# A change to a kernel

A Trainium2 kernel in raw Bass. Each change is traced through the code before it is run; then its result is given, and at the end why.

## The inputs

From the reference program:

~~~python
kernel_name = 'mk_adj_ffn_d4_adj_r2_8b2232'
~~~

The reference program's inputs, by name, type and shape:

~~~text
x: float32 [64, 128, 128]
adj: float32 [64, 128, 128]
L0_gnn_W_rel: float32 [128, 128]
L0_gnn_b_rel: float32 [128]
L0_gnn_W_root: float32 [128, 128]
L0_gnn_ln_gamma: float32 [128]
L0_gnn_ln_beta: float32 [128]
L0_ffn_U_i: float32 [128, 128]
L0_ffn_V_i: float32 [128, 128]
L0_ffn_b_i: float32 [128]
L0_ffn_U_f: float32 [128, 128]
L0_ffn_V_f: float32 [128, 128]
L0_ffn_b_f: float32 [128]
L0_ffn_U_c: float32 [128, 128]
L0_ffn_V_c: float32 [128, 128]
L0_ffn_b_c: float32 [128]
L0_ffn_U_o: float32 [128, 128]
L0_ffn_V_o: float32 [128, 128]
L0_ffn_b_o: float32 [128]
L1_gnn_weight: float32 [256, 128]
L1_gnn_bias: float32 [128]
L1_ffn_Wr: float32 [128, 8]
L1_ffn_br: float32 [8]
L1_ffn_W1: float32 [8, 128, 256]
L1_ffn_b1: float32 [8, 256]
L1_ffn_W2: float32 [8, 256, 128]
L1_ffn_b2: float32 [8, 128]
L1_ffn_gamma: float32 [128]
L1_ffn_beta: float32 [128]
L2_gnn_Wq: float32 [128, 128]
L2_gnn_Wk: float32 [128, 128]
L2_gnn_Wv: float32 [128, 128]
L2_gnn_Wo: float32 [128, 128]
L2_gnn_bo: float32 [128]
L2_ffn_Wr: float32 [128, 8]
L2_ffn_W1s: float32 [128, 512]
L2_ffn_b1s: float32 [512]
L2_ffn_W2s: float32 [512, 128]
L2_ffn_b2s: float32 [128]
L2_ffn_W1p: float32 [8, 128, 512]
L2_ffn_b1p: float32 [8, 512]
L2_ffn_W2p: float32 [8, 512, 128]
L2_ffn_b2p: float32 [8, 128]
L3_gnn_weight: float32 [128, 128]
L3_gnn_bias: float32 [128]
L3_ffn_router_w: float32 [32, 128]
L3_ffn_router_b: float32 [32]
L3_ffn_W1: float32 [32, 128, 32]
L3_ffn_b1: float32 [32, 32]
L3_ffn_W2: float32 [32, 32, 128]
L3_ffn_b2: float32 [32, 128]
~~~

## The kernel

This version passes the check below. Parts that the changes do not touch are left out, as marked.

~~~python
import concourse.bass as bass
from concourse import mybir
from contextlib import ExitStack
FP32 = mybir.dt.float32
INT32 = mybir.dt.int32
UINT32 = mybir.dt.uint32
ALU = mybir.AluOpType
ACT = mybir.ActivationFunctionType
AX = mybir.AxisListType
P = 128
B, T, H = 64, 128, 128
G = 4
NG = B // G
GW = G * T
# ... lines 15 to 21 left out
HP = 32
# ... lines 23 to 26 left out
E3, F3 = 32, 32
C3 = E3 * F3 // P
EC3 = E3 // C3
SPARSITY = 0.01
# ... lines 31 to 53 left out
def unrolled(n, parts):
    in_turn(n, [(lag, lambda i, emit=emit: emit(i, i % 2, i // 2)) for lag, emit in parts])
def reused(eng, sem, i, lag, per=1):
    if isinstance(i, int) and i < lag:
        return
    eng.wait_ge(sem, (i - (lag - 1)) * per)
def program(nc, a, out):
    ctx = ExitStack()
    with ctx:
# ... lines 63 to 68 left out
        def lb(name, shape, dt=FP32):
            return layers[0].enter_context(nc.sbuf_tensor(name, shape, dt))
# ... lines 71 to 76 left out
        def sems(phase, names):
            release()
            held.extend(nc.alloc_semaphore(name=f"{phase}_{n}") for n in names.split())
            return type("Signals", (), dict(zip(names.split(), held)))
        X = sb("X", [P, B * H])
        AT = sb("AT", [P, B * T])
        FEAT = sb("FEAT", [P, B * T])
        AUX = sb("AUX", [P, B * T + B])
        EXP = sb("EXP", [P, 6144])
        BANKS = ctx.enter_context(nc.psum_tensor("BANKS", [P, 8, 512], FP32))
        PS = [BANKS[:, k, :] for k in range(8)]
        ident = sb("ident", [P, P])
        ones = sb("ones", [P, P])
# ... lines 90 to 93 left out
        STATS = sb("STATS", [P, 2, G, 6])
        MV = sb("MV", [P, 2, G, 2])
        RS = sb("RS", [P, 2, 5, G])
        STATSB = sb("STATSB", [P, 2, G, 6])
        MVB = sb("MVB", [P, 2, G, 2])
        RSB = sb("RSB", [P, 2, 2, G])
        WA = sb("WA", [P, 2, GW])
        WB = sb("WB", [P, 2, GW])
        WC = sb("WC", [P, 2, GW])
        WD = sb("WD", [P, 2, GW])
        WC2 = sb("WC2", [P, 2, GW])
        WF = sb("WF", [P, 2, GW])
        WE = sb("WE", [P, 2, GW])
        GATES = sb("GATES", [P, 2, B])
        POS = sb("POS", [P, 2, B], INT32)
        def cols(t, i, w=GW, at=0, n=None):
            n = w if n is None else n
            return t[:, i * w + at:i * w + at + n] if isinstance(i, int) else t[:, bass.ds(i * w + at, n)]
        def tile(t, k):
            return t[:, k * T:(k + 1) * T]
# ... lines 114 to 118 left out
        def column(v):
            return v.rearrange("(p a) -> p a", a=1)
# ... lines 121 to 143 left out
        def transpose4(pe, ps, src, s_done):
            for k in range(G):
                last = pe.transpose(tile(ps, k), tile(src, k), ident[:])
            last.then_inc(s_done, 1)
# ... lines 148 to 186 left out
                def stats(i, par, half):
                    wait_apart(v, (s.in0, s.in1)[par], 32 * half + 32)
                    statistics(v, i, par, STATS, MV, s.raw, s.mv)
# ... lines 190 to 202 left out
                def norm2(i, par, half):
                    v.wait_ge(s.rstd2, i + 1)
                    reused(v, s.x_ps, i, 2)
                    normalise(v, i, par, WE, MVB, RSB, 1, s.xn2)
# ... lines 207 to 221 left out
                def dev2(i, par, half):
                    inverse_deviation(pool, i, par, MVB, RSB, s.mv2, s.var2, s.rstd2)
# ... lines 224 to 249 left out
                def back(i, par, half):
                    pe.wait_ge(s.relu, i + 1)
                    reused(pe, s.x2, i, 1)
                    transpose4(pe, PS[4], WD[:, par], s.back)
                def xT(i, par, half):
                    pe.wait_ge(s.xn2, i + 1)
                    reused(pe, s.xT, i, 1)
                    transpose4(pe, PS[5], WE[:, par], s.x_ps)
# ... lines 258 to 272 left out
                def relu(i, par, half):
                    act.wait_ge(s.conv, i + 1)
                    reused(act, s.back, i, 2)
                    act.activation(WD[:, par], PS[3], ACT.Relu, bias=W["b0"][:]).then_inc(s.relu, 1)
                def xT(i, par, half):
                    act.wait_ge(s.x_ps, i + 1)
                    dst = FEAT_v[:, G * i:G * i + G, :] if isinstance(i, int) else FEAT_v[:, bass.ds(i * G, G), :]
                    act.copy(dst, PS[5].rearrange("p (b t) -> p b t", b=G)).then_inc(s.xT, 1)
# ... lines 281 to 304 left out
            def _(pool):
                pool.memset(HS[:, 0:B], 0.0).then_inc(s.zero, 1)
                pool.memset(cell[:, 1, :], 0.0).then_inc(s.zero, 1)
# ... lines 308 to 396 left out
                def dev(i, par, half):
                    inverse_deviation(pool, i, par, MV, RS, s.mv, s.var, s.rstd)
                def dev2(i, par, half):
                    inverse_deviation(pool, i, par, MVB, RSB, s.mv2, s.var2, s.rstd2)
# ... lines 401 to 420 left out
                def norm(i, par, half):
                    v.wait_ge(s.rstd, i + 1)
                    reused(v, s.x_ps, i, 2)
                    normalise(v, i, par, WA, MV, RS, 1, s.xn)
# ... lines 425 to 533 left out
            def _(pool):
                pool.iota(PIDX1[:], [[0, 1]], base=0, channel_multiplier=1, allow_small_or_imprecise_dtypes=True
                          ).then_inc(s.pidx, 1)
# ... lines 537 to 704 left out
                def stats(i):
                    v.wait_ge(s.z, i + 1)
                    v.bn_stats(STATSB[:, i % 2, 0, :], Z1[:, i % 4, :]).then_inc(s.raw, 1)
# ... lines 708 to 710 left out
                def norm(i):
                    v.scalar_tensor_tensor(D1[:, i % 2, 0:H], Z1[:, i % 4, :], MVB[:, i % 2, 0, 0:1], gam[:], ALU.subtract, ALU.mult
                                           ).then_inc(s.n, 1)
# ... lines 714 to 748 left out
                def dev(i, par, half):
                    inverse_deviation(pool, i, par, MV, RS, s.mv, s.var, s.rstd)
# ... lines 751 to 760 left out
                def stats(i, par, half):
                    statistics(v, i, par, STATS, MV, s.raw, s.mv)
# ... lines 763 to 801 left out
        NEGMAX = lb("NEGMAX", [P, 2, HEADS])
# ... lines 803 to 903 left out
                def add(i, par, half):
                    v.wait_ge(s.y, i + 1)
                    v.tensor_tensor(cols(X, i, H), cols(X, i, H), PS[4][:, 0:H], ALU.add).then_inc(s.x1, 1)
# ... lines 907 to 918 left out
        MR = lb("MR", [P, 4, G, E2])
        MS = lb("MS", [P, E2])
        CAR = lb("CAR", [P, 4, E2])
# ... lines 922 to 930 left out
        R_SEND = 7
# ... lines 932 to 941 left out
        sent2 = nc.dram_tensor("scratch_sent2", (ROWS2, ROW2), FP32, kind="Internal").ap()
# ... lines 943 to 946 left out
        with nc.Block() as block:
# ... lines 948 to 963 left out
            def _(pool):
# ... lines 965 to 970 left out
                pool.affine_select(out=UPPER[:], in_=ones[:], compare_op=ALU.is_gt, fill=0.0, base=0,
                                   pattern=[[1, P]], channel_multiplier=-1).then_inc(s.ctab, 1)
                def dev(i):
                    inverse_deviation(pool, i, i % 2, MV, RS, s.mv, s.var, s.rstd)
                def send(i):
# ... lines 976 to 986 left out
            def _(pe):
# ... lines 988 to 993 left out
                def logits(i):
# ... lines 995 to 999 left out
                def up(i):
# ... lines 1001 to 1007 left out
                def down(i):
# ... lines 1009 to 1015 left out
                def rank(i):
# ... lines 1017 to 1020 left out
                    dst = PS[6][:, 0:G * E2]
                    pe.matmul(dst, UPPER[:], MR[:, i % 4].rearrange("p g e -> p (g e)"), start=True, stop=False, skip_group_check=True)
                    for k in range(G - 1):
                        rest = MR[:, i % 4, k, :].unsqueeze(1).to_broadcast([P, G - 1 - k, E2])
                        pe.matmul(PS[6][:, (k + 1) * E2:G * E2].rearrange("p (g e) -> p g e", e=E2), ones[:], rest,
                                  start=False, stop=False, skip_group_check=True)
                    before = CAR[:, i % 4, :].unsqueeze(1).to_broadcast([P, G, E2])
# ... lines 1028 to 1033 left out
            def _(act):
# ... lines 1035 to 1039 left out
                def twin(i):
                    act.wait_ge(s.xn, i + 1)
                    act.copy(OUTBOX[:, i % R_SEND, 1, :, 0:H], OUTBOX[:, i % R_SEND, 0, :, 0:H]).then_inc(s.twin, 1)
                def gelu(i):
# ... lines 1044 to 1046 left out
                    for c in range(C2):
                        act.wait_ge(s.h_ps, i * C2 + c + 1)
                        act.activation(HSH[:, i % 2, c * GW:(c + 1) * GW], PS[2 + c % 2], ACT.Gelu,
                                       bias=b1_2[:, c:c + 1]).then_inc(s.gelu, 1)
# ... lines 1051 to 1055 left out
            def _(v):
                def stats(i):
                    statistics(v, i, i % 2, STATS, MV, s.raw, s.mv)
                def norm(i):
                    slot, par = i % R_SEND, i % 2
# ... lines 1061 to 1068 left out
                def top(i):
# ... lines 1070 to 1082 left out
                def choice(i):
                    par, ring = i % 2, i % 4
# ... lines 1085 to 1099 left out
                def place(i):
# ... lines 1101 to 1109 left out
                def add(i):
                    v.wait_ge(s.y, i + 1)
                    v.tensor_tensor(cols(X, i), cols(X, i), PS[4 + i % 2], ALU.add).then_inc(s.add, 1)
# ... lines 1113 to 1131 left out
        BT = room(4096, C2 * NT2).rearrange("p (c t) -> p c t", c=C2)
# ... lines 1133 to 1143 left out
        with nc.Block() as block:
            @block.gpsimd
            def _(pool):
# ... lines 1147 to 1150 left out
                pool.affine_select(out=TRI[:], in_=TRI[:], compare_op=ALU.is_ge, fill=0.0, base=0,
                                   pattern=[[1, E2], [-1, E2]], channel_multiplier=0).then_inc(s.tri, 1)
                def send(t):
# ... lines 1154 to 1160 left out
            def _(sp):
                def load(t):
# ... lines 1163 to 1179 left out
            def _(pe):
# ... lines 1181 to 1186 left out
                def turn(t):
# ... lines 1188 to 1190 left out
                def up(t):
# ... lines 1192 to 1198 left out
                def down(t):
# ... lines 1200 to 1211 left out
            def _(act):
                def gelu(t):
                    act.wait_ge(s.h_ps, t + 1)
                    reused(act, s.y_ps, t, R_H)
                    for c in range(C2):
                        last = act.activation(tile(HR[:, t % R_H], c), tile(PS[2 + t % 2], c), ACT.Gelu,
                                              bias=BT[:, c, t:t + 1])
# ... lines 1219 to 1222 left out
            def _(v):
# ... lines 1224 to 1236 left out
                v.tensor_tensor(GE, TT.unsqueeze(2).to_broadcast([P, NT2, E2]), CUM[:].unsqueeze(1).to_broadcast([P, NT2, E2]),
                                ALU.is_ge).then_inc(s.ge, 1)
                v.wait_ge(s.ge, 1)
                v.reduce_sum(TOE, GE, AX.X).then_inc(s.sel, 1)
                v.tensor_tensor(PRP, GE, NTF[:].unsqueeze(1).to_broadcast([P, NT2, E2]), ALU.mult).then_inc(s.prp, 1)
                v.wait_ge(s.prp, 1)
                v.reduce_sum(PREV, PRP, AX.X).then_inc(s.prv, 1)
                v.wait_ge(s.sel, 1)
                v.tensor_scalar(EOF[:], TOE, float(E2 - 1), None, ALU.min).then_inc(s.ex, 1)
                v.wait_ge(s.prv, 1)
                v.tensor_tensor(DD, TT, PREV, ALU.subtract).then_inc(s.dd, 1)
                v.wait_ge(s.ex, 1)
                v.tensor_scalar(ONEH, EOF[:], PIDX[:, 0:1], None, ALU.is_equal).then_inc(s.oneh, 1)
                v.tensor_copy(EOFI[:], EOF[:]).then_inc(s.ex, 1)
                v.wait_ge(s.dd, 1)
                v.tensor_scalar(DD, DD, float(P), None, ALU.mult).then_inc(s.dd, 1)
                v.wait_ge(s.dd, 2)
                v.scalar_tensor_tensor(ROWF, TOE, float(CAP2), DD, ALU.mult, ALU.add).then_inc(s.row, 1)
                v.wait_ge(s.ex, 2)
                v.wait_ge(s.row, 1)
                v.tensor_copy(ROWI[:], ROWF).then_inc(s.tab, 1)
                v.wait_ge(load_e2, 4 * 16)
                v.tensor_tensor(B2BC[:], B2BC[:], B2SH[:].unsqueeze(1).to_broadcast([P, E2, H]), ALU.add).then_inc(s.b2, 1)
                v.wait_ge(s.bb, 1)
                v.tensor_copy(BT[:, 0:2, :], PS[6].rearrange("p (c t) -> p c t", c=2)[:, :, 0:NT2])
                v.tensor_copy(BT[:, 2:4, :], PS[7].rearrange("p (c t) -> p c t", c=2)[:, :, 0:NT2]).then_inc(s.bt, 1)
                def xT(t):
                    v.wait_ge(s.t_ps, t + 1)
                    reused(v, s.h_ps, t, 3)
                    v.tensor_copy(XTI[:, t % 3, :], PS[t % 2][:, 0:P]).then_inc(s.xT, 1)
                def result(t):
                    e = v.value_load(EOFI[0:1, t:t + 1], min_val=0, max_val=E2 - 1)
                    v.wait_ge(s.y_ps, t + 1)
                    if t >= R_OUT:
                        v.wait_ge(s_out[t % R_OUT], 16 * (t // R_OUT))
                    v.tensor_tensor(YO[:, t % R_OUT, :], PS[4 + t % 2][:, 0:H],
                                    B2BC[:].rearrange("p e d -> p (e d)")[:, bass.ds(e * H, H)], ALU.add).then_inc(s.y, 1)
# ... lines 1274 to 1287 stand in the diff
        LG3 = lb("LG3", [P, 2, G, E3])
# ... lines 1289 to 1393 stand in the diff
                            b = G * i + k
                            x = cols(X, b, H)
                            last = v.scalar_tensor_tensor(x, GOT[:, i % 3, n, k * H:(k + 1) * H], GATES[:, n, b:b + 1], x,
# ... lines 1397 to 1418 stand in the diff
                    wait_apart(v, s.lg, i + 1)
                    for k in range(G):
                        last = v.max(TOP3[:, par, k, :], LG3[:, par, k, :])
                    last.then_inc(s.top, 1)
                    wait_apart(v, s.top, i + 1)
# ... lines 1424 to 1534 stand in the diff
    import numpy as np
    import concourse.bacc as bacc
    from concourse.bass_utils import run_bass_kernel_spmd
    nc = bacc.Bacc("TRN2", target_bir_lowering=False, num_devices=1)
    arrays, aps = {}, {}
    for name, value in inputs.items():
        v = np.ascontiguousarray(value)
        arrays["in_" + name] = v
        aps[name] = nc.dram_tensor("in_" + name, v.shape, mybir.dt.from_np(v.dtype), kind="ExternalInput").ap()
    for name in ("Wq", "Wk", "Wv", "Wo"):
        wt = np.ascontiguousarray(np.asarray(inputs["L2_gnn_" + name]).T)
        arrays[f"in_L2_gnn_{name}_T"] = wt
        aps[f"L2_gnn_{name}_T"] = nc.dram_tensor(f"in_L2_gnn_{name}_T", wt.shape, FP32, kind="ExternalInput").ap()
    for name, shape in (("L2_ffn_b1s", (C2, P)), ("L3_ffn_router_w", (E3, H))):
        wt = np.ascontiguousarray(np.asarray(inputs[name]).reshape(shape).T)
        arrays[f"in_{name}_T"] = wt
        aps[f"{name}_T"] = nc.dram_tensor(f"in_{name}_T", wt.shape, FP32, kind="ExternalInput").ap()
    out = nc.dram_tensor("out_x", (B, T, H), FP32, kind="ExternalOutput").ap()
    program(nc, aps, out)
    return run_bass_kernel_spmd(nc, [arrays], core_ids=[0]).results[0]["out_x"]
~~~

## The check

Each version is built for the chip and then run in the instruction-level simulator with its race detector on. The run must end, and the outputs must be finite and agree with the reference within bounds. A version can fail by a data race, a semaphore race, a deadlock, NaN or inf, wrong values, a read of memory that it has not written, or a refusal by the build. The simulator fills memory that was never written with NaN and refuses most reads of bytes that still belong to an earlier tile. The race detector takes semaphore waits and drains, with what follows from them, as order. Queue order serves between TensorE's matmuls and transposes, except in the row-tile case below; on another engine it does not order a compute instruction's write after an earlier compute instruction's read, whatever the distance. It also counts as data races, when nothing orders them, two engines on one PSUM bank and 32-partition quadrant, reads included; two matmuls from different row tiles of one tiling mode into one bank and quadrant; and two Pool instructions in which different Q7 cores both read or both write the same 16 partitions, the cores being counted from each operand's start partition. A wait on an engine's compute instruction covers its earlier compute instructions. Most reads of SBUF or PSUM bytes last written under another tensor's name are refused, padding included.

## Change 1, to the kernel above

~~~diff
--- before.py
+++ after.py
@@ -1274,14 +1274,15 @@
                 v.wait_ge(s.b2, 1)
                 in_turn(NT2, [(0, xT), (2, result)])
         layer()
-        s = sems("l3", "w raw mv var rstd xn x_ps xT sw_ps sw conv relu back x1 raw2 mv2 var2 rstd2 xn2 f_ps f keep "
-                       "lg_ps lg top idx idf hot hT_ps hot_T pos neg dw dws g1 g2 got0 got1 got2 half used")
+        s = sems("l3", "w raw mv var rstd xn x_ps xT sw_ps sw conv x1 raw2 mv2 var2 rstd2 nb xn2 ids twin f_ps f "
+                       "lg_ps lg top idx idf hot ms car rk rb pp pf pos neg posw dw dws g1 ctab got0 got1 got2 half used blank "
+                       "sent0 sent1 sent2 sent3 sent4 sent5 sent6")
         s_got = (s.got0, s.got1, s.got2)
         GOT = EXP[:, 0:3 * 2 * GW].rearrange("p (a n k) -> p a n k", a=3, n=2)
         dw = lb("dw", [H, H])
         dwn = lb("dwn", [H, H])
         w3 = lb("w3", [H, H])
-        b3g = lb("b3g", [H, 1])
+        b3row = lb("b3row", [1, H])
         rw3 = lb("rw3", [H, E3])
         rb3 = lb("rb3", [P, E3])
         iota32 = lb("iota32", [P, E3])
@@ -1289,105 +1290,160 @@
         TOP3 = lb("TOP3", [P, 2, G, 8])
         IDX3 = lb("IDX3", [P, 2, G, 8], UINT32)
         IDXG3 = lb("IDXG3", [P, 2, G, 8])
-        HOT = lb("HOT", [P, 2, G, E3])
-        HOT_T = AUX[0:E3, 0:B * T]
+        HOT = lb("HOT", [P, 4, G, E3])
+        CAR3 = lb("CAR3", [P, 4, E3])
+        MS3 = lb("MS3", [P, E3])
+        RB3 = lb("RB3", [P, G, E3])
+        PP3 = lb("PP3", [P, G, E3])
+        PF3 = lb("PF3", [P, 2, G])
+        EBASE3 = lb("EBASE3", [P, G, E3])
+        UPPER3 = lb("UPPER3", [P, P])
+        POS3 = lb("POS3", [P, B], INT32)
+        IDS3 = lb("IDS3", [P, B], INT32)
         b2_3 = lb("b2_3", [E3, H])
-        NONE = -1e30
+        b1_3 = lb("b1_3", [E3, F3])
+        CAP3 = B * T + P
+        ROWS3 = E3 * CAP3 + E3 * P
+        ROW3 = H + 3
+        NONE3 = lb("NONE3", [P, H + 2 + 2 * E3])
+        sent3 = nc.dram_tensor("scratch_sent3", (ROWS3, ROW3), FP32, kind="Internal").ap()
+        made3 = nc.dram_tensor("scratch_made3", (B * T + 2 * E3 * P, H), FP32, kind="Internal").ap()
+        R_SEND3 = 7
+        s_sent3 = (s.sent0, s.sent1, s.sent2, s.sent3, s.sent4, s.sent5, s.sent6)
+        OUTBOX3 = FEAT[:, 0:R_SEND3 * G * ROW3].rearrange("p (a k w) -> p a k w", a=R_SEND3, k=G)
+        OUTBOX3_I = FEAT[:, 0:R_SEND3 * G * ROW3].bitcast(INT32).rearrange("p (a k w) -> p a k w", a=R_SEND3, k=G)
+        W1_3 = EXP[:, 3072:3072 + E3 * F3]
+        load_e3 = ctx.enter_context(nc.semaphore("load_e3"))
         with nc.Block() as block:
             @block.sync
             def _(sp):
                 sp.dma_start(w3[:], a["L3_gnn_weight"]).then_inc(s.w, 16)
-                sp.dma_start(b3g[:], column(a["L3_gnn_bias"])).then_inc(s.w, 16)
+                sp.dma_start(b3row[:], a["L3_gnn_bias"].rearrange("(o h) -> o h", o=1)).then_inc(s.w, 16)
                 sp.dma_start(rw3[:], a["L3_ffn_router_w_T"]).then_inc(s.w, 16)
                 sp.dma_start(rb3[:], a["L3_ffn_router_b"].partition_broadcast(P)).then_inc(s.w, 16)
-                sp.dma_start(b2_3[:], a["L3_ffn_b2"]).then_inc(s.w, 16)
                 def fetch(i):
                     reused(sp, s.used, i, 3)
                     for n in range(2):
                         rows = made2[n * B * T + i * GW:n * B * T + (i + 1) * GW, :].rearrange("(k p) h -> p k h", k=G)
                         sp.dma_start(GOT[:, i % 3, n, :].rearrange("p (k h) -> p k h", k=G), rows).then_inc(s_got[i % 3], 16)
-                in_turn(NG, [(0, fetch)])
+                def later(i):
+                    if i == 0:
+                        sp.dma_start(b2_3[:], a["L3_ffn_b2"]).then_inc(load_e3, 16)
+                        sp.dma_start(b1_3[:], a["L3_ffn_b1"]).then_inc(load_e3, 16)
+                        sp.dma_start(W1_3.rearrange("p (e f) -> p e f", e=E3), a["L3_ffn_W1"].rearrange("e d f -> d e f")
+                                     ).then_inc(load_e3, 16)
+                        sp.wait_ge(s.ctab, 3)
+                        for k in range(E3):
+                            sp.dma_start(sent3[E3 * CAP3 + k * P:E3 * CAP3 + (k + 1) * P, :], NONE3[:, E3 + k:E3 + k + ROW3]
+                                         ).then_inc(s.blank, 16)
+                in_turn(NG, [(0, fetch), (2, later)])
+                sp.wait_ge(s.blank, 1 + E3 * 16)
             @block.gpsimd
             def _(pool):
                 pool.iota(iota32[:], [[1, E3]], base=0, channel_multiplier=0, allow_small_or_imprecise_dtypes=True
                           ).then_inc(s.g1, 1)
-                def dev(i, par, half):
-                    inverse_deviation(pool, i, par, MV, RS, s.mv, s.var, s.rstd)
-                def dev2(i, par, half):
-                    inverse_deviation(pool, i, par, MVB, RSB, s.mv2, s.var2, s.rstd2)
-                def keep(i, par, half):
-                    pool.wait_ge(s.f, i + 1)
-                    pool.tensor_copy(cols(FEAT, i), WF[:, par]).then_inc(s.keep, 1)
-                unrolled(NG, [(1, dev), (3, dev2), (5, keep)])
+                pool.iota(EBASE3[:], [[0, G], [CAP3, E3]], base=0, channel_multiplier=0, allow_small_or_imprecise_dtypes=True)
+                pool.iota(IDS3[:], [[T, B]], base=0, channel_multiplier=1)
+                pool.memset(NONE3[:], 0.0).then_inc(s.blank, 1)
+                pool.memset(CAR3[:, 0, :], 0.0).then_inc(s.ctab, 1)
+                pool.affine_select(out=UPPER3[:], in_=ones[:], compare_op=ALU.is_gt, fill=0.0, base=0,
+                                   pattern=[[1, P]], channel_multiplier=-1).then_inc(s.ctab, 1)
+                pool.wait_ge(s.blank, 1)
+                pool.iota(NONE3[:, H + 2:H + 2 + 2 * E3].bitcast(INT32), [[P, 2 * E3]], base=B * T, channel_multiplier=1
+                          ).then_inc(s.ctab, 1)
+                def dev(i):
+                    inverse_deviation(pool, i, i % 2, MV, RS, s.mv, s.var, s.rstd)
+                def dev2(i):
+                    inverse_deviation(pool, i, i % 2, MVB, RSB, s.mv2, s.var2, s.rstd2)
+                def send(i):
+                    pool.wait_ge(s.pos, i + 1)
+                    pool.wait_ge(s.twin, i + 1)
+                    for k in range(G):
+                        b = G * i + k
+                        pool.indirect_dma_start(out=sent3, out_offset=bass.IndirectOffsetOnAxis(ap=POS3[:, b:b + 1], axis=0),
+                                                in_=OUTBOX3[:, i % R_SEND3, k, :], in_offset=None).then_inc(s_sent3[i % R_SEND3], 16)
+                in_turn(NG, [(0, dev), (2, dev2), (6, send)])
+                for r in range(R_SEND3):
+                    pool.wait_ge(s_sent3[r], G * 16 * len(range(r, NG, R_SEND3)))
             @block.tensor
             def _(pe):
-                def xT(i, par, half):
+                def xT(i):
                     pe.wait_ge(s.xn, i + 1)
                     reused(pe, s.xT, i, 1)
-                    transpose4(pe, PS[0], WA[:, par], s.x_ps)
-                def support(i, par, half):
+                    transpose4(pe, PS[0], WA[:, i % 2], s.x_ps)
+                def support(i):
                     pe.wait_ge(s.xT, i + 1)
                     reused(pe, s.sw, i, 1)
                     for k in range(G):
-                        last = pe.matmul(tile(PS[1], k), tile(WB[:, par], k), dw[:], start=True, stop=True)
+                        last = pe.matmul(tile(PS[1], k), tile(WB[:, i % 2], k), dw[:], start=True, stop=True)
                     last.then_inc(s.sw_ps, 1)
-                def conv(i, par, half):
+                def conv(i):
+                    bank = PS[2 + i % 2]
+                    reused(pe, s.x1, i, 2)
+                    pe.matmul(bank.rearrange("p (g h) -> p g h", g=G), ones[0:1, :], b3row[:].unsqueeze(1).to_broadcast([1, G, H]),
+                              start=True, stop=False, skip_group_check=True)
                     pe.wait_ge(s.sw, i + 1)
-                    reused(pe, s.relu, i, 1)
-                    for k in range(G):
-                        last = pe.matmul(tile(PS[2], k), tile(WC2[:, par], k), cols(AT, i, GW, k * T, T),
-                                         start=True, stop=True)
+                    for k in range(G):
+                        last = pe.matmul(tile(bank, k), cols(AT, i, GW, k * T, T), tile(WC2[:, i % 2], k),
+                                         start=False, stop=(k == G - 1), skip_group_check=True)
                     last.then_inc(s.conv, 1)
-                def back(i, par, half):
-                    pe.wait_ge(s.relu, i + 1)
-                    reused(pe, s.x1, i, 1)
-                    transpose4(pe, PS[3], WD[:, par], s.back)
-                def feat(i, par, half):
+                def feat(i):
                     pe.wait_ge(s.xn2, i + 1)
                     reused(pe, s.f, i, 1)
-                    transpose4(pe, PS[4], WE[:, par], s.f_ps)
-                def logits(i, par, half):
+                    for k in range(G):
+                        last = pe.transpose(tile(PS[4], k), tile(WE[:, i % 2], k), ident[:])
+                    last.then_inc(s.f_ps, 1)
+                def logits(i):
                     pe.wait_ge(s.f, i + 1)
                     reused(pe, s.lg, i, 1)
                     for k in range(G):
-                        last = pe.matmul(PS[5][:, k * E3:(k + 1) * E3], tile(WF[:, par], k), rw3[:], start=True, stop=True)
+                        last = pe.matmul(PS[5][:, k * E3:(k + 1) * E3], tile(WF[:, i % 2], k), rw3[:], start=True, stop=True)
                     last.then_inc(s.lg_ps, 1)
-                def hot(i, par, half):
+                def rank(i):
                     pe.wait_ge(s.hot, i + 1)
-                    reused(pe, s.hot_T, i, 1)
-                    for k in range(G):
-                        last = pe.transpose(PS[6][0:E3, k * T:(k + 1) * T], HOT[:, par, k, :], ident[:])
-                    last.then_inc(s.hT_ps, 1)
-                pe.wait_ge(s.w, 5 * 16)
+                    if i:
+                        pe.wait_ge(s.car, i)
+                        pe.wait_ge(s.rb, i)
+                    dst = PS[6][:, 0:G * E3]
+                    pe.matmul(dst, UPPER3[:], HOT[:, i % 4].rearrange("p g e -> p (g e)"), start=True, stop=False, skip_group_check=True)
+                    for k in range(G - 1):
+                        rest = HOT[:, i % 4, k, :].unsqueeze(1).to_broadcast([P, G - 1 - k, E3])
+                        pe.matmul(PS[6][:, (k + 1) * E3:G * E3].rearrange("p (g e) -> p g e", e=E3), ones[:], rest,
+                                  start=False, stop=False, skip_group_check=True)
+                    before = CAR3[:, i % 4, :].unsqueeze(1).to_broadcast([P, G, E3])
+                    pe.matmul(dst.rearrange("p (g e) -> p g e", e=E3), ones[:], before,
+                              start=False, stop=True, skip_group_check=True).then_inc(s.rk, 1)
+                pe.wait_ge(s.w, 4 * 16)
                 pe.wait_ge(s.dws, 1)
-                pipelined(pe, NG, [(2, conv), (1, xT), (4, logits), (1, support), (2, back), (3, feat), (5, hot)])
+                pe.wait_ge(s.ctab, 2)
+                in_turn(NG, [(2, conv), (1, xT), (5, rank), (4, logits), (1, support), (3, feat)])
             @block.scalar
             def _(act):
-                def xT(i, par, half):
+                def xT(i):
                     act.wait_ge(s.x_ps, i + 1)
                     reused(act, s.sw_ps, i, 2)
-                    act.copy(WB[:, par], PS[0]).then_inc(s.xT, 1)
-                def support(i, par, half):
+                    act.copy(WB[:, i % 2], PS[0]).then_inc(s.xT, 1)
+                def support(i):
                     act.wait_ge(s.sw_ps, i + 1)
                     reused(act, s.conv, i, 2)
-                    act.copy(WC2[:, par], PS[1]).then_inc(s.sw, 1)
-                def relu(i, par, half):
-                    act.wait_ge(s.conv, i + 1)
-                    reused(act, s.back, i, 2)
-                    act.activation(WD[:, par], PS[2], ACT.Relu, bias=b3g[:]).then_inc(s.relu, 1)
-                def feat(i, par, half):
+                    act.copy(WC2[:, i % 2], PS[1]).then_inc(s.sw, 1)
+                def norm2(i):
+                    slot, par = i % R_SEND3, i % 2
+                    act.wait_ge(s.nb, i + 1)
+                    reused(act, s.f_ps, i, 2)
+                    for k in range(G):
+                        last = act.activation(tile(WE[:, par], k), cols(X, G * i + k, H), ACT.Identity,
+                                              scale=OUTBOX3[:, slot, k, H:H + 1], bias=OUTBOX3[:, slot, k, H + 1:H + 2])
+                    last.then_inc(s.xn2, 1)
+                    act.copy(OUTBOX3[:, slot, :, 0:H], cols(X, i).rearrange("p (k h) -> p k h", k=G)).then_inc(s.twin, 1)
+                def feat(i):
                     act.wait_ge(s.f_ps, i + 1)
-                    reused(act, s.keep, i, 2)
                     reused(act, s.lg_ps, i, 2)
-                    act.copy(WF[:, par], PS[4]).then_inc(s.f, 1)
-                def hot(i, par, half):
-                    act.wait_ge(s.hT_ps, i + 1)
-                    act.copy(cols(HOT_T, i), PS[6][0:E3, :]).then_inc(s.hot_T, 1)
-                act.wait_ge(s.w, 5 * 16)
-                pipelined(act, NG, [(2, relu), (1, xT), (1, support), (3, feat), (5, hot)])
+                    act.copy(WF[:, i % 2], PS[4]).then_inc(s.f, 1)
+                in_turn(NG, [(1, xT), (1, support), (3, norm2), (3, feat)])
             @block.vector
             def _(v):
-                def combine(i, par, half):
+                def combine(i):
                     v.wait_ge(s_got[i % 3], 2 * 16 * (i // 3 + 1))
                     for n in range(2):
                         for k in range(G):
@@ -1397,22 +1453,28 @@
                                                           ALU.mult, ALU.add)
                         last.then_inc((s.half, s.used)[n], 1)
                         v.wait_ge((s.half, s.used)[n], i + 1)
-                def stats(i, par, half):
-                    statistics(v, i, par, STATS, MV, s.raw, s.mv)
-                def norm(i, par, half):
+                def stats(i):
+                    statistics(v, i, i % 2, STATS, MV, s.raw, s.mv)
+                def norm(i):
                     v.wait_ge(s.rstd, i + 1)
                     reused(v, s.x_ps, i, 2)
-                    normalise(v, i, par, WA, MV, RS, 1, s.xn)
-                def add(i, par, half):
-                    v.wait_ge(s.back, i + 1)
-                    v.tensor_tensor(cols(X, i), cols(X, i), PS[3], ALU.add).then_inc(s.x1, 1)
+                    normalise(v, i, i % 2, WA, MV, RS, 1, s.xn)
+                def add(i):
+                    v.wait_ge(s.conv, i + 1)
+                    v.scalar_tensor_tensor(cols(X, i), PS[2 + i % 2], 0.0, cols(X, i), ALU.max, ALU.add).then_inc(s.x1, 1)
                     wait_apart(v, s.x1, i + 1)
-                    statistics(v, i, par, STATSB, MVB, s.raw2, s.mv2)
-                def norm2(i, par, half):
+                    statistics(v, i, i % 2, STATSB, MVB, s.raw2, s.mv2)
+                def shift(i):
+                    slot, par = i % R_SEND3, i % 2
                     v.wait_ge(s.rstd2, i + 1)
-                    reused(v, s.f_ps, i, 2)
-                    normalise(v, i, par, WE, MVB, RSB, 1, s.xn2)
-                def top(i, par, half):
+                    if i >= R_SEND3:
+                        v.wait_ge(s_sent3[slot], G * 16 * (i // R_SEND3))
+                    v.tensor_copy(OUTBOX3_I[:, slot, :, H + 2], IDS3[:, G * i:G * i + G]).then_inc(s.ids, 1)
+                    v.tensor_copy(OUTBOX3[:, slot, :, H], RSB[:, par, 1, :])
+                    v.scalar_tensor_tensor(OUTBOX3[:, slot, :, H + 1], MVB[:, par, :, 0], -1.0, RSB[:, par, 1, :], ALU.mult, ALU.mult
+                                           ).then_inc(s.nb, 1)
+                def top(i):
+                    par = i % 2
                     v.wait_ge(s.lg_ps, i + 1)
                     v.tensor_tensor(LG3[:, par], PS[5][:, 0:G * E3].rearrange("p (g e) -> p g e", g=G),
                                     rb3[:].unsqueeze(1).to_broadcast([P, G, E3]), ALU.add).then_inc(s.lg, 1)
@@ -1424,111 +1486,234 @@
                     for k in range(G):
                         last = v.max_index(IDX3[:, par, k, :], TOP3[:, par, k, :], LG3[:, par, k, :])
                     last.then_inc(s.idx, 1)
+                def choice(i):
+                    par, ring = i % 2, i % 4
                     v.wait_ge(s.idx, i + 1)
                     v.tensor_copy(IDXG3[:, par], IDX3[:, par]).then_inc(s.idf, 1)
                     v.wait_ge(s.idf, i + 1)
-                    reused(v, s.hT_ps, i, 2)
-                    for k in range(G):
-                        last = v.tensor_scalar(HOT[:, par, k, :], iota32[:], IDXG3[:, par, k, 0:1], None, ALU.is_equal)
-                    last.then_inc(s.hot, 1)
-                v.wait_ge(s.w, 5 * 16)
-                v.tensor_scalar(dw[:], w3[:], SPARSITY, None, ALU.is_gt).then_inc(s.pos, 1)
+                    reused(v, s.rk, i, 3)
+                    v.tensor_tensor(HOT[:, ring], iota32[:].unsqueeze(1).to_broadcast([P, G, E3]),
+                                    IDXG3[:, par, :, 0].unsqueeze(2).to_broadcast([P, G, E3]), ALU.is_equal).then_inc(s.hot, 1)
+                    v.wait_ge(s.hot, i + 1)
+                    v.reduce_sum(MS3[:], HOT[:, ring].rearrange("p g e -> p e g"), AX.X).then_inc(s.ms, 1)
+                    v.wait_ge(s.ms, i + 1)
+                    v.tensor_tensor(CAR3[:, (i + 1) % 4, :], CAR3[:, ring, :], MS3[:], ALU.add).then_inc(s.car, 1)
+                def place(i):
+                    v.wait_ge(s.rk, i + 1)
+                    v.tensor_tensor(RB3[:].rearrange("p g e -> p (g e)"), PS[6][:, 0:G * E3],
+                                    EBASE3[:].rearrange("p g e -> p (g e)"), ALU.add).then_inc(s.rb, 1)
+                    v.wait_ge(s.rb, i + 1)
+                    v.tensor_tensor(PP3[:], HOT[:, i % 4], RB3[:], ALU.mult).then_inc(s.pp, 1)
+                    v.wait_ge(s.pp, i + 1)
+                    v.reduce_sum(PF3[:, i % 2, :], PP3[:], AX.X).then_inc(s.pf, 1)
+                    v.wait_ge(s.pf, i + 1)
+                    v.tensor_copy(POS3[:, G * i:G * i + G], PF3[:, i % 2, :]).then_inc(s.pos, 1)
+                v.wait_ge(s.w, 4 * 16)
+                v.tensor_scalar(dw[:], w3[:], SPARSITY, None, ALU.is_gt).then_inc(s.posw, 1)
                 v.tensor_scalar(dwn[:], w3[:], -SPARSITY, None, ALU.is_lt).then_inc(s.neg, 1)
                 v.wait_ge(s.neg, 1)
-                v.wait_ge(s.pos, 1)
+                v.wait_ge(s.posw, 1)
                 v.tensor_tensor(w3[:], dw[:], dwn[:], ALU.subtract).then_inc(s.dw, 1)
                 v.wait_ge(s.dw, 1)
                 v.tensor_scalar(dw[:], w3[:], SPARSITY, None, ALU.mult).then_inc(s.dws, 1)
                 v.wait_ge(s.g1, 1)
-                unrolled(NG, [(3, norm2), (1, norm), (0, combine), (0, stats), (2, add), (4, top)])
-        s = sems("ex3", "w gb g1 g2 h_ps h hid y back x1")
-        HID = E3 * F3
-        W1_3 = EXP[:, 0:HID].rearrange("p (c n) -> p c n", c=C3)
-        W2_3 = EXP[:, HID:2 * HID].rearrange("p (c d) -> p c d", c=C3)
-        GATE = EXP[0:E3, 2 * HID:3 * HID]
-        H3 = EXP[:, 3 * HID:3 * HID + 4 * GW].rearrange("p (a n) -> p a n", a=4)
+                v.wait_ge(s.ctab, 3)
+                in_turn(NG, [(1, norm), (3, shift), (0, combine), (0, stats), (6, place), (5, choice), (2, add), (4, top)])
+        s = sems("ex3", "tot ai bi nt b0 tri cu zr blank ge sel prp prv ex dd row oneh tab bb bt xn t_ps xT h_ps h hT_ps hT y_ps y "
+                        "in0 in1 in2 in3 in4 in5 in6 in7 in8 in9 in10 in11 out0 out1 out2 out3 out4 out5 out6 out7 out8 out9 out10 out11 w2a w2b w2c")
+        NT3 = B * T // P + E3
+        NQ = NT3 // 4
+        R3 = 12
+        s_in3 = (s.in0, s.in1, s.in2, s.in3, s.in4, s.in5, s.in6, s.in7, s.in8, s.in9, s.in10, s.in11)
+        s_out3 = (s.out0, s.out1, s.out2, s.out3, s.out4, s.out5, s.out6, s.out7, s.out8, s.out9, s.out10, s.out11)
+        XI3 = FEAT[:, 0:R3 * ROW3].rearrange("p (a n) -> p a n", a=R3)
+        XI3_I = FEAT[:, 0:R3 * ROW3].bitcast(INT32).rearrange("p (a n) -> p a n", a=R3)
+        XN3 = FEAT[:, 2400:2400 + 4 * H].rearrange("p (a n) -> p a n", a=4)
+        XT3 = FEAT[:, 3200:3200 + 4 * P].rearrange("p (a n) -> p a n", a=4)
+        HRAW = FEAT[:, 3712:3712 + 2 * P].rearrange("p (a n) -> p a n", a=2)
+        HT3 = FEAT[:, 3968:3968 + 2 * P].rearrange("p (a n) -> p a n", a=2)
+        YO3 = FEAT[:, 4224:4224 + R3 * H].rearrange("p (a n) -> p a n", a=R3)
+        s_w3 = (s.w2a, s.w2b, s.w2c)
+        W2S3 = AUX[:, 0:3 * H].rearrange("p (a d) -> p a d", a=3)
+        GE3 = AUX[:, 4096:4096 + NT3 * E3].rearrange("p (t e) -> p t e", e=E3)
+        PRP3 = EXP[:, 0:NT3 * E3].rearrange("p (t e) -> p t e", e=E3)
+        room3 = lambda at, n: EXP[:, at:at + n]
+        TT3 = room3(4200, NT3)
+        PREV3, TOE3, DD3, ROWF3, EOF3 = (room3(4300 + 100 * k, NT3) for k in range(5))
+        ONEH3 = room3(4900, NT3)
+        BT3 = room3(5000, NQ)
+        TRI3 = WA[:].rearrange("p a n -> p (a n)").rearrange("p (e f) -> p e f", e=E3)
+        CUP3 = WB[:].rearrange("p a n -> p (a n)").rearrange("p (e f) -> p e f", e=E3)
+        ZROW3 = lb("ZROW3", [P, E3], INT32)
+        AI3 = lb("AI3", [P, E3], INT32)
+        BI3 = lb("BI3", [P, E3], INT32)
+        NTF3 = lb("NTF3", [P, E3])
+        CUM3 = lb("CUM3", [P, E3])
+        PIDX3 = lb("PIDX3", [P, 1])
+        EOFI3 = lb("EOFI3", [P, NT3], INT32)
+        ROWI3 = lb("ROWI3", [P, NT3], INT32)
+        with nc.Block() as block:
+            @block.gpsimd
+            def _(pool):
+                pool.iota(TT3, [[1, NT3]], base=0, channel_multiplier=0, allow_small_or_imprecise_dtypes=True)
+                pool.iota(PIDX3[:], [[0, 1]], base=0, channel_multiplier=1, allow_small_or_imprecise_dtypes=True)
+                pool.memset(TRI3, 1.0).then_inc(s.b0, 1)
+                pool.wait_ge(s.b0, 1)
+                pool.affine_select(out=TRI3, in_=TRI3, compare_op=ALU.is_ge, fill=0.0, base=0,
+                                   pattern=[[1, E3], [-1, E3]], channel_multiplier=0).then_inc(s.tri, 1)
+                def send(t):
+                    pool.wait_ge(s.y, t // 4 + 1)
+                    pool.indirect_dma_start(out=made3, out_offset=bass.IndirectOffsetOnAxis(ap=XI3_I[:, t % R3, H + 2:ROW3], axis=0),
+                                            in_=YO3[:, t % R3, :], in_offset=None).then_inc(s_out3[t % R3], 16)
+                in_turn(NT3, [(0, send)])
+                for k in range(R3):
+                    pool.wait_ge(s_out3[k], 16 * (NT3 // R3))
+            @block.sync
+            def _(sp):
+                def load(t):
+                    r = sp.value_load(ROWI3[0:1, t:t + 1], min_val=0, max_val=ROWS3 - P)
+                    if t >= R3:
+                        sp.wait_ge(s_out3[t % R3], 16 * (t // R3))
+                    sp.dma_start(XI3[:, t % R3, :], sent3[bass.ds(r, P), :]).then_inc(s_in3[t % R3], 16)
+                sp.wait_ge(s.zr, 1)
+                for e in range(E3):
+                    r = sp.value_load(ZROW3[0:1, e:e + 1], min_val=0, max_val=ROWS3 - P)
+                    sp.dma_start(sent3[bass.ds(r, P), :], NONE3[:, e:e + ROW3]).then_inc(s.blank, 16)
+                sp.wait_ge(s.tab, 1)
+                sp.wait_ge(s.blank, E3 * 16)
+                def second(t):
+                    q, j = t // 4, t % 4
+                    e = sp.value_load(EOFI3[0:1, t:t + 1], min_val=0, max_val=E3 - 1)
+                    if j == 0:
+                        reused(sp, s.y_ps, q, 3, 4)
+                    sp.dma_start(W2S3[F3 * j:F3 * (j + 1), q % 3, :], a["L3_ffn_W2"][bass.ds(e, 1)].rearrange("o f d -> (o f) d")
+                                 ).then_inc(s_w3[q % 3], 16)
+                in_turn(NT3, [(0, load), (2, second)])
+            @block.tensor
+            def _(pe):
+                pe.matmul(PS[7][:, 0:E3], ones[:], CAR3[:, NG % 4, :], start=True, stop=True).then_inc(s.tot, 1)
+                pe.wait_ge(load_e3, 3 * 16)
+                pe.wait_ge(s.oneh, 1)
+                for j in range(4):
+                    last = pe.matmul(PS[6][F3 * j:F3 * (j + 1), 0:NQ], b1_3[:],
+                                     ONEH3[0:E3, :].rearrange("p (q j) -> p j q", j=4)[:, j, :], start=True, stop=True)
+                last.then_inc(s.bb, 1)
+                def turn(t):
+                    pe.wait_ge(s.xn, t + 1)
+                    reused(pe, s.xT, t, 2)
+                    pe.transpose(PS[t % 2][:, 0:P], XN3[:, t % 4, :], ident[:]).then_inc(s.t_ps, 1)
+                def up(t):
+                    q, j = t // 4, t % 4
+                    e = pe.value_load(EOFI3[0:1, t:t + 1], min_val=0, max_val=E3 - 1)
+                    pe.wait_ge(s.xT, t + 1)
+                    if j == 0:
+                        reused(pe, s.h, q, 2)
+                    pe.matmul(PS[2 + q % 2][:, j * F3:(j + 1) * F3], XT3[:, t % 4, :], W1_3[:, bass.ds(e * F3, F3)],
+                              start=True, stop=True).then_inc(s.h_ps, 1)
+                def flip(t):
+                    q = t // 4
+                    if t % 4 == 3:
+                        pe.wait_ge(s.h, q + 1)
+                        reused(pe, s.hT, q, 2)
+                        pe.transpose(PS[4 + q % 2][:, 0:P], HRAW[:, q % 2, :], ident[:]).then_inc(s.hT_ps, 1)
+                def down(t):
+                    q, j = t // 4, t % 4
+                    rows = slice(F3 * j, F3 * (j + 1))
+                    dst = tile(PS[6 + q % 2], j)
+                    if j == 0:
+                        pe.wait_ge(s.hT, q + 1)
+                        pe.wait_ge(s_w3[q % 3], 64 * (q // 3 + 1))
+                        reused(pe, s.y, q, 2)
+                    pe.matmul(dst, ONEH3[0:E3, t:t + 1].to_broadcast([E3, P]), b2_3[:], start=True, stop=False)
+                    pe.matmul(dst, HT3[rows, q % 2, :], W2S3[rows, q % 3, :], start=False, stop=True).then_inc(s.y_ps, 1)
+                pe.wait_ge(s.tab, 1)
+                pe.wait_ge(s.bt, 1)
+                in_turn(NT3, [(0, turn), (1, up), (2, flip), (6, down)])
+            @block.scalar
+            def _(act):
+                def norm(t):
+                    act.wait_ge(s_in3[t % R3], 16 * (t // R3 + 1))
+                    reused(act, s.t_ps, t, 4)
+                    act.activation(XN3[:, t % 4, :], XI3[:, t % R3, 0:H], ACT.Identity, scale=XI3[:, t % R3, H:H + 1],
+                                   bias=XI3[:, t % R3, H + 1:H + 2]).then_inc(s.xn, 1)
+                def hidden(t):
+                    q = t // 4
+                    if t % 4 == 3:
+                        act.wait_ge(s.hT_ps, q + 1)
+                        reused(act, s.y_ps, q, 2, 4)
+                        act.activation(HT3[:, q % 2, :], PS[4 + q % 2][:, 0:P], ACT.Relu, bias=BT3[:, q:q + 1]).then_inc(s.hT, 1)
+                act.wait_ge(s.bt, 1)
+                in_turn(NT3, [(0, norm), (3, hidden)])
+            @block.vector
+            def _(v):
+                v.wait_ge(s.tot, 1)
+                v.tensor_tensor(ZROW3[:], PS[7][:, 0:E3], EBASE3[:, 0, :], ALU.add).then_inc(s.zr, 1)
+                v.tensor_scalar(AI3[:], PS[7][:, 0:E3], float(P - 1), None, ALU.add).then_inc(s.ai, 1)
+                v.wait_ge(s.ai, 1)
+                v.tensor_scalar(BI3[:], AI3[:], 7, None, ALU.arith_shift_right).then_inc(s.bi, 1)
+                v.wait_ge(s.bi, 1)
+                v.tensor_copy(NTF3[:], BI3[:]).then_inc(s.nt, 1)
+                v.wait_ge(s.nt, 1)
+                v.wait_ge(s.tri, 1)
+                v.tensor_tensor(CUP3, TRI3, NTF3[:].unsqueeze(1).to_broadcast([P, E3, E3]), ALU.mult).then_inc(s.cu, 1)
+                v.wait_ge(s.cu, 1)
+                v.reduce_sum(CUM3[:], CUP3, AX.X).then_inc(s.cu, 1)
+                v.wait_ge(s.cu, 2)
+                v.tensor_tensor(GE3, TT3.unsqueeze(2).to_broadcast([P, NT3, E3]), CUM3[:].unsqueeze(1).to_broadcast([P, NT3, E3]),
+                                ALU.is_ge).then_inc(s.ge, 1)
+                v.wait_ge(s.ge, 1)
+                v.reduce_sum(TOE3, GE3, AX.X).then_inc(s.sel, 1)
+                v.tensor_tensor(PRP3, GE3, NTF3[:].unsqueeze(1).to_broadcast([P, NT3, E3]), ALU.mult).then_inc(s.prp, 1)
+                v.wait_ge(s.prp, 1)
+                v.reduce_sum(PREV3, PRP3, AX.X).then_inc(s.prv, 1)
+                v.wait_ge(s.sel, 1)
+                v.tensor_scalar(EOF3, TOE3, float(E3 - 1), None, ALU.min).then_inc(s.ex, 1)
+                v.wait_ge(s.prv, 1)
+                v.tensor_tensor(DD3, TT3, PREV3, ALU.subtract).then_inc(s.dd, 1)
+                v.wait_ge(s.ex, 1)
+                v.tensor_scalar(ONEH3, EOF3, PIDX3[:, 0:1], None, ALU.is_equal).then_inc(s.oneh, 1)
+                v.tensor_copy(EOFI3[:], EOF3).then_inc(s.ex, 1)
+                v.wait_ge(s.dd, 1)
+                v.tensor_scalar(DD3, DD3, float(P), None, ALU.mult).then_inc(s.dd, 1)
+                v.wait_ge(s.dd, 2)
+                v.scalar_tensor_tensor(ROWF3, TOE3, float(CAP3), DD3, ALU.mult, ALU.add).then_inc(s.row, 1)
+                v.wait_ge(s.ex, 2)
+                v.wait_ge(s.row, 1)
+                v.tensor_copy(ROWI3[:], ROWF3).then_inc(s.tab, 1)
+                v.wait_ge(s.bb, 1)
+                v.tensor_copy(BT3, PS[6][:, 0:NQ]).then_inc(s.bt, 1)
+                def xT(t):
+                    v.wait_ge(s.t_ps, t + 1)
+                    reused(v, s.h_ps, t, 4)
+                    v.tensor_copy(XT3[:, t % 4, :], PS[t % 2][:, 0:P]).then_inc(s.xT, 1)
+                def raw(t):
+                    q = t // 4
+                    if t % 4 == 3:
+                        v.wait_ge(s.h_ps, t + 1)
+                        reused(v, s.hT_ps, q, 2)
+                        v.tensor_copy(HRAW[:, q % 2, :], PS[2 + q % 2][:, 0:P]).then_inc(s.h, 1)
+                def result(t):
+                    q = t // 4
+                    if t % 4 == 3:
+                        v.wait_ge(s.y_ps, t + 1)
+                        for k in range(4):
+                            u = 4 * q + k
+                            if u >= R3:
+                                v.wait_ge(s_out3[u % R3], 16 * (u // R3))
+                        at = (4 * q) % R3
+                        v.scalar_tensor_tensor(YO3[:, at:at + 4, :], PS[6 + q % 2].rearrange("p (k h) -> p k h", k=4), 0.0,
+                                               XI3[:, at:at + 4, 0:H], ALU.max, ALU.add).then_inc(s.y, 1)
+                v.wait_ge(s.bt, 1)
+                in_turn(NT3, [(0, xT), (1, raw), (6, result)])
+        s = sems("out", "stored")
         with nc.Block() as block:
             @block.sync
             def _(sp):
-                sp.dma_start(W1_3.rearrange("p c (e f) -> p (c e) f", e=EC3), a["L3_ffn_W1"].rearrange("e d f -> d e f")
-                             ).then_inc(s.w, 16)
-                sp.dma_start(W2_3, a["L3_ffn_W2"].rearrange("(c e) f d -> (e f) c d", c=C3)).then_inc(s.w, 16)
-                sp.dma_start(GATE, a["L3_ffn_b1"].rearrange("e f -> (e f)").partition_broadcast(E3)).then_inc(s.gb, 16)
-            @block.gpsimd
-            def _(pool):
-                pool.wait_ge(s.gb, 16)
-                pool.affine_select(out=GATE, in_=GATE, compare_op=ALU.is_ge, fill=NONE, base=0, pattern=[[1, HID]],
-                                   channel_multiplier=-F3).then_inc(s.g1, 1)
-                pool.wait_ge(s.g1, 1)
-                pool.affine_select(out=GATE, in_=GATE, compare_op=ALU.is_ge, fill=NONE, base=F3 - 1, pattern=[[-1, HID]],
-                                   channel_multiplier=F3).then_inc(s.g2, 1)
-            @block.tensor
-            def _(pe):
-                def up(i, c):
-                    u = i * C3 + c
-                    reused(pe, s.h, u, 4) if isinstance(i, int) else pe.wait_ge(s.h, u - 3)
-                    bank = PS[c % 4]
-                    pe.matmul(bank, W1_3[:, c, :], cols(FEAT, i), start=True, stop=False)
-                    pe.matmul(bank, GATE[:, c * P:(c + 1) * P], cols(HOT_T, i), start=False, stop=True).then_inc(s.h_ps, 1)
-                def down(i, c, par):
-                    pe.wait_ge(s.h, i * C3 + c + 1)
-                    if c == 0:
-                        reused(pe, s.y, i, 2)
-                    last = pe.matmul(PS[4 + par], W2_3[:, c, :], H3[:, c % 4, :], start=(c == 0), stop=False)
-                    if c == C3 - 1:
-                        last = pe.matmul(PS[4 + par], b2_3[:], cols(HOT_T, i), start=False, stop=True)
-                    last.then_inc(s.hid, 1)
-                def group(i, par, half):
-                    for c in range(C3):
-                        up(i, c)
-                        if c >= 2:
-                            down(i, c - 2, par)
-                        elif not (isinstance(i, int) and i == 0):
-                            down(i - 1, C3 - 2 + c, 1 - par)
-                def back(i, par, half):
-                    if isinstance(i, int) and i == NG - 1:
-                        for c in (C3 - 2, C3 - 1):
-                            down(i, c, par)
-                    pe.wait_ge(s.y, i + 1)
-                    reused(pe, s.x1, i, 1)
-                    transpose4(pe, PS[6], WD[:, par], s.back)
-                pe.wait_ge(s.w, 32)
-                pe.wait_ge(s.g2, 1)
-                pipelined(pe, NG, [(0, group), (1, back)])
-            @block.scalar
-            def _(act):
-                def hidden(i, c):
-                    u = i * C3 + c
-                    act.wait_ge(s.h_ps, u + 1)
-                    reused(act, s.hid, u, 4) if isinstance(i, int) else act.wait_ge(s.hid, u - 3)
-                    act.activation(H3[:, c % 4, :], PS[c % 4], ACT.Relu).then_inc(s.h, 1)
-                def group(i, par, half):
-                    for c in range(C3):
-                        hidden(i, c)
-                        if c == 2 and not (isinstance(i, int) and i == 0):
-                            result(i - 1, 1 - par)
-                def result(i, par):
-                    act.wait_ge(s.hid, (i + 1) * C3)
-                    reused(act, s.back, i, 2)
-                    act.activation(WD[:, par], PS[4 + par], ACT.Relu).then_inc(s.y, 1)
-                act.wait_ge(s.w, 32)
-                pipelined(act, NG, [(0, group)])
-                result(NG - 1, (NG - 1) % 2)
-            @block.vector
-            def _(v):
-                def add(i, par, half):
-                    v.wait_ge(s.back, i + 1)
-                    v.tensor_tensor(cols(X, i), cols(X, i), PS[6], ALU.add).then_inc(s.x1, 1)
-                pipelined(v, NG, [(0, add)])
-        s = sems("out", "stored")
-        out_v = out.rearrange("(g b) t h -> g t b h", b=G)
-        with nc.Block() as block:
-            @block.sync
-            def _(sp):
-                for g in range(0, NG, 4):
-                    sp.dma_start(out.rearrange("b t h -> t b h")[:, G * g:G * (g + 4), :],
-                                 X[:, g * GW:(g + 4) * GW].rearrange("p (b h) -> p b h", h=H)).then_inc(s.stored, 16)
-                sp.wait_ge(s.stored, 16 * (NG // 4))
+                flat = out.rearrange("b t h -> (b t) h")
+                for g in range(4):
+                    rows = slice(g * B * T // 4, (g + 1) * B * T // 4)
+                    sp.dma_start(flat[rows, :], made3[rows, :]).then_inc(s.stored, 16)
+                sp.wait_ge(s.stored, 4 * 16)
         release()
         layer()
 def kernel(**inputs):
~~~

### Trace

1. Hunks in order.
 - Semaphore list of l3 replaced. `b3g` becomes `b3row` [1,H].
 - New CAR3, MS3, RB3, PP3, PF3, EBASE3, UPPER3, POS3, IDS3, b1_3 and NONE3, with DRAM `sent3` and `made3`. FEAT becomes OUTBOX3. W1_3 sits at EXP 3072:4096.
 - l3 sync: the loads plus 32 blanking DMAs. l3 gpsimd: iotas, memsets, `dev`, `dev2`, `send`.
 - l3 tensor: conv into banks 2 and 3 with a K=1 bias matmul, `rank` into bank 6. l3 scalar: `norm2` and the twin copy. l3 vector: `shift`, `choice`, `place`.
 - ex3: rewritten as 96 routed tiles, 12 slots, banks 0-7, W2 fetched in slots of 32 partitions.
 - Output: DRAM to DRAM from `made3`.

2. Are the index ranges inside their tensors? NONE3 is 128+2+64 = 194 wide. The last blanking slice is 32+31+131 = 194, which fits. The id column is NONE3[130+32+k], value 8192+128(32+k)+p, largest 16383. `made3` has 8192+8192 = 16384 rows. CAP3 = 8320, ROWS3 = 266240+4096 = 270336. Tiles in use number 64 to 95 of 96, so surplus tiles take at most k = 31 of the tail, ending exactly at ROWS3. FP32 holds these integers, being below 2^24.

3. Do the EXP, FEAT and AUX regions clash? NT3 = 96, and PRP3 is 0:3072, ending where W1_3 begins. TT3 is 4200:4296, the next five end at 4796, ONEH3 is 4900:4996 and BT3 5000:5024. In FEAT, XI3 is 0:1572, XN3 2400:2912, XT3 3200:3712, HRAW to 3968, HT3 to 4224, YO3 to 5760. GE3 ends at 7168 in AUX. All are disjoint. The odd float values in the blank rows are small integer bit patterns, which are finite.

4. l3 blank semaphore: the memset adds 1, then Pool waits `s.blank` 1. The DMAs start only after `s.ctab` 3, and the third ctab increment comes from the iota behind that wait. Different increments cannot meet Pool's wait. The final count is 1+32*16 = 513, as written.

5. l3 single buffers: may `reduce_sum(MS3...)` of trip 1 overtake the read of MS3 by trip 0's CAR3 add? Between them stands `v.wait_ge(s.idf, i + 1)`, whose increment comes from a later Vector instruction than that add, and it covers earlier ones. RB3 is read by the `s.pp` instruction and PP3 by the `s.pf` one, both waited for before the next `place`. CAR3 slot (i+1)%4 was last read by rank(i-3); `reused(v, s.rk, i, 3)` waits rk >= i-2, which covers it. HOT's slot is covered by the same wait on PE, and place(i-4) by many Vector waits.

6. OUTBOX3: shift(7) writes slot 0 after `s_sent3[0]` reaches 64, the four DMAs of send(0). norm2 waits `nb`, so the twin copy is behind it. send waits `pos` and `twin`; shift(i) is earlier on Vector than place(i). RSB parity: dev2(i+2) waits mv2 of add(i+2), issued at step i+4, after shift(i) at step i+3. These are ordered.

7. l3 deadlock: at step s=8 PE runs conv(6), xT(7), rank(3), logits(4). rank(3) needs choice(3), which Vector reaches at step 8 after norm(7), shift(5), combine(8), stats(8) and place(2). place(2) needs rank(2) of step 7. top(4) follows choice(3) and needs logits(4), which follows rank(3). No cycle. At step 0 nothing waits on missing work.

8. conv's bias: the K=1 matmul starts at row 0 and the next ones have K=128. They share a bank, but the tiling modes differ, so the rule on row tiles of one mode does not take them. The bank is started once, by the bias over all 512 columns, and the rest use start=False, which accumulates. The orientation swap gives out[t,h] with AT stationary, equal to the old result after its transpose.

9. ex3 preparation: b1 matmuls read partitions 0:32 for every j and write partitions 32j of bank 6: one row tile, four column tiles, disjoint quadrants. Vector reads bank 6 after `s.bb`, and PE's main loop waits `s.bt`. ZROW3 reads bank 7 after `s.tot`, and bank 7 is rewritten only after `s.bt`.

10. ex3 slots: load(12) waits `s_out3[0]` 16. send(0) needs `s.y` 1, that is result(3), needing down(3) at PE step 9, after turn(9). load(9) has no such wait. For load(92) the group of tile 80 finishes at step 89, before turn(92). W2 slot q%3 waits y_ps >= 4(q-2), i.e. group q-3 done, and each slot collects 64 per use. No deadlock appears.

11. `down`: which PE rows does each matmul use? The first is `pe.matmul(dst, ONEH3[0:E3, t:t + 1].to_broadcast([E3, P]), b2_3[:], start=True, stop=False)`: K=32 on partitions 0:32, row tile 0, M=128. The second is `pe.matmul(dst, HT3[rows, q % 2, :], W2S3[rows, q % 3, :], start=False, stop=True)`: K=32 on partitions 32j:32j+32, row tile j, M=128.
 - t=0: j=0, both in row tile 0, columns 0:128 of bank 6. Queue order serves.
 - t=1: j=1, b2 in row tile 0 and HT3 in row tile 32, the same dst, tile 1 of bank 6, all four quadrants. Same mode, 32 rows by 128 columns. Is anything between them? No wait stands there; waits occur only at j=0, before the first matmul.
 - t=2: b2 from row tile 0 follows HT3's row tile 32 of t=1 in the same bank, again with no wait.
 - Middle trip t=50: q=12, j=2, bank 6, row tiles 0 and 64. Last trip t=95: q=23, j=3, bank 7, row tiles 0 and 96.

12. Does disjointness or in-order execution close this? The destination is identical, not disjoint, and the second accumulates onto the first. The Trainium skill (PSUM — Partial Sum Buffer) states that two TensorE writes from different row tiles of one tiling mode into one bank and quadrant raise a collision, or silently give wrong sums at 1-2 columns, so software must synchronise them. The check likewise denies queue order across row tiles. Nothing closes the question.

13. Remaining: `result` reads banks 6 and 7 after y_ps 4q+4, and the next write to that bank, by group q+2, waits `s.y` >= q+1. The output DMAs follow the block, and Pool waits 16*8 on each `s_out3`. These are sound.

14. Weighing: index ranges, rings and semaphore totals hold on the printed lines, and no illegal operand shows. The one fault is in `down`, from t=1 on, on every schedule: two row tiles write one bank and quadrant with no wait. The forecast is a data race in ex3.

Verdict before the run: it fails with a data race (chance of passing: 8 in 100).

### Result

The version failed with a data race.

~~~text
PsumBankConflict: PSUM bank conflict (core 0): PE WRITE(BANKS) and the earlier PE WRITE(BANKS) both use PSUM bank 6, partitions 0-31, and nothing orders them: the earlier instruction is PE instruction #6978 and engine PE is only synchronized with PE instructions through #6972. PSUM collision: two Tensor Engine matmuls from different row tiles (stationary operands at SBUF partitions 0 and 32, tiling mode 32x128) write the same PSUM bank quadrant (partitions 0-127 and 0-127) without ordering. The PE array runs different row tiles of one tiling mode concurrently; on trn2 this is NRT error 1004 (PSUM_COLLISION) at 4 or more fp32 columns per matmul and silently wrong sums at 1-2 columns.
Prior Instruction I-38950 :  PE Matmult out=[dt.float32@BANKS_set+3200:[[4096, 128], [1, 128]]] in=[dt.float32@b2_3_set:[[128, 32], [1, 128]], dt.float32@EXP_set+4901:[[6144, 32], [0, 128]]] start_tensor_calc=True stop_tensor_calc=False tile_size=(32, 128) tile_position=(0, 0) 
Current Instruction I-38951 :  PE Matmult out=[dt.float32@BANKS_set+3200:[[4096, 128], [1, 128]]] in=[dt.float32@AUX_set+264192:[[8256, 32], [1, 128]], dt.float32@FEAT_set+266112:[[8192, 32], [1, 128]]] start_tensor_calc=False stop_tensor_calc=True tile_size=(32, 128) tile_position=(32, 0)  update:S[ex3_y_ps]++1
~~~

## Trying a fix

Steps 11 and 12 found it: I-38950 is the `b2_3` matmul of t=1 in row tile 0, I-38951 its `HT3` matmul in row tile 32, both on bank 6. Completion waits are needed inside each tile and before the next tile's `b2_3` matmul.

~~~diff
--- before.py
+++ after.py
@@ -1520,5 +1520,5 @@
                 v.wait_ge(s.ctab, 3)
                 in_turn(NG, [(1, norm), (3, shift), (0, combine), (0, stats), (6, place), (5, choice), (2, add), (4, top)])
-        s = sems("ex3", "tot ai bi nt b0 tri cu zr blank ge sel prp prv ex dd row oneh tab bb bt xn t_ps xT h_ps h hT_ps hT y_ps y "
+        s = sems("ex3", "tot ai bi nt b0 tri cu zr blank ge sel prp prv ex dd row oneh tab bb bt xn t_ps xT h_ps h hT_ps hT yb y_ps y "
                         "in0 in1 in2 in3 in4 in5 in6 in7 in8 in9 in10 in11 out0 out1 out2 out3 out4 out5 out6 out7 out8 out9 out10 out11 w2a w2b w2c")
         NT3 = B * T // P + E3
@@ -1625,5 +1625,8 @@
                         pe.wait_ge(s_w3[q % 3], 64 * (q // 3 + 1))
                         reused(pe, s.y, q, 2)
-                    pe.matmul(dst, ONEH3[0:E3, t:t + 1].to_broadcast([E3, P]), b2_3[:], start=True, stop=False)
+                    if t:
+                        pe.wait_ge(s.y_ps, t)
+                    pe.matmul(dst, ONEH3[0:E3, t:t + 1].to_broadcast([E3, P]), b2_3[:], start=True, stop=False).then_inc(s.yb, 1)
+                    pe.wait_ge(s.yb, t + 1)
                     pe.matmul(dst, HT3[rows, q % 2, :], W2S3[rows, q % 3, :], start=False, stop=True).then_inc(s.y_ps, 1)
                 pe.wait_ge(s.tab, 1)
~~~

`s.yb` reaches t+1 only when the bias matmul of tile t has finished, and `s.y_ps` reaches t only when tile t-1 has, so both row-tile crossings are ordered. Each wait counts increments issued earlier on PE, so no cycle arises. One semaphore is added to 56. The remaining risk is a later fault that this early stop in ex3 hid, in the ring slots, the scatter or the values. Chance of passing: 85 in 100.

The patched version passed the check.

The run confirms that ordering both crossings ends the conflict and that nothing hidden behind it fails the check; the patched version was not run on a chip. The patch cures the fault. At j=0 both added waits are more than needed: the two matmuls share row tile 0, and the previous tile wrote the other bank. At j=1 the wait on `s.y_ps` is more than needed too, since both matmuls of the previous tile ran in row tile 0. So the try's line that the waits are needed in each tile and before each next one is too wide. No run tested either wait alone.

## Why change 1 failed

The deciding rule stands in the message and in the Trainium skill (PSUM — Partial Sum Buffer): different row tiles of one tiling mode must not write one bank and quadrant unordered. Before the change, the ex3 matmuls with K=32, on `GATE` and `b2_3`, all started at partition 0, and the others had K=128, so no two row tiles of one mode shared a bank.

A chip would be harmed too: at 128 fp32 columns the page and the message give error 1004. That was not run on a chip.

The trace in hindsight. Steps 11 and 12 decided it, and their finding holds. One phrase of step 11, "again with no wait" at t=2, is too wide: between `down(1)` and `down(2)` PE does wait, in `turn(8)` and `up(7)` on `s.xn` and `s.xT`, but those waits cover no PE instruction later than `turn(7)`, which precedes `down(1)`, so they do not order the pair. The failing run stopped at the first pair, so it showed nothing of the later ones, such as t=50 or t=95. The patched version orders them as well, and its run brought no further report. Nor did either run report step 8's bias pair in `conv`, which the patch does not touch. The step orders in steps 6, 7 and 10, and the order of `turn(7)`, `down(1)`, `turn(8)`, `up(7)` and `down(2)` given here, rest on `in_turn`, whose body is among the left-out lines; the fault inside `down(1)` does not.

To carry over. When small-K matmuls write one PSUM bank, at the same columns or not, list the start partition of each stationary operand. Two different row tiles of one tiling mode on one bank and quadrant need a wait or a drain between them that covers the earlier one, since TensorE queue order does not serve there.
